# A change to a kernel

A Trainium2 kernel in raw Bass. Each change is traced through the code before it is run; then its result is given, and at the end why.

## The inputs

From the reference program:

~~~python
kernel_name = 'mk_lm_tower_d1_tok_ids768_r4_3c4454'
~~~

The reference program's inputs, by name, type and shape:

~~~text
x: int32 [2, 2048]
L0_tok_color_W: float32 [4, 64]
L0_tok_shape_W: float32 [4, 64]
L0_tok_quantity_W: float32 [4, 64]
L0_tok_special_W: float32 [6, 192]
L0_attn_norm1_w: float32 [192]
L0_attn_in_proj_w: float32 [192, 920]
L0_attn_conv_w: float32 [512, 4]
L0_attn_conv_b: float32 [512]
L0_attn_dt_bias: float32 [24]
L0_attn_A_log: float32 [24]
L0_attn_D: float32 [24]
L0_attn_out_proj_w: float32 [384, 192]
L0_attn_norm2_w: float32 [192]
L0_attn_w_gate: float32 [192, 768]
L0_attn_w_up: float32 [192, 768]
L0_attn_w_down: float32 [768, 192]
L0_ffn_gate_weight: float32 [8, 192]
L0_ffn_gate_bias: float32 [8]
L0_ffn_w1: float32 [8, 128, 192]
L0_ffn_w2: float32 [8, 192, 128]
L0_ffn_w3: float32 [8, 128, 192]
L0_ffn_sw1: float32 [128, 192]
L0_ffn_sw2: float32 [192, 128]
L0_ffn_sw3: float32 [128, 192]
~~~

## The kernel

This version passes the check below. Parts that the changes do not touch are left out, as marked.

~~~python
from contextlib import ExitStack
import concourse.bass as bass
from concourse import mybir
ALU = mybir.AluOpType
ACT = mybir.ActivationFunctionType
AX_X = mybir.AxisListType.X
F32 = mybir.dt.float32
F16 = mybir.dt.float16
BF16 = mybir.dt.bfloat16
I32 = mybir.dt.int32
NB = 2
L = 2048
Q = 128
NC = L // Q
D = 192
DH, DT = 128, D - 128
V = 70
DI = 384
NH, HD = 24, 16
NS = 64
KC = 4
NM = (DI + 2 * NS) // 128
# ... lines 23 to 26 left out
HG = 4
DT_AT = 64
NQ = NH // HG
KT = DI // 128
ZD = DI + NH
# ... lines 32 to 39 left out
assert sorted(h for unit in UNITS for h in unit) == list(range(NH)) and len(UNITS) == NQ
# ... lines 41 to 51 left out
def later(c):
    return not (isinstance(c, int) and c == 0)
# ... lines 54 to 63 left out
def program(nc, tokens, position, vocab_ids, table, weights, norms, conv_w, conv_b, shared_rows, d_skip, w_out, w_down,
            w2, identity, lower_ones, head_rows, pair_rows, spread_rows, out):
    with ExitStack() as ctx:
# ... lines 67 to 92 left out
        wo = sb("wo", [128, DI // 128, D])
# ... lines 94 to 143 left out
        xw = sb("xw", [128, NB, DI])
# ... lines 145 to 148 left out
        state = sb("state", [128, NB, DI])
# ... lines 150 to 195 left out
        bank = [ctx.enter_context(nc.psum_tensor(f"bank{i}", [128, 512], F32)) for i in range(8)]
        p_pair = bank[0:2]
        p_out = bank[2:4]
        p_misc, p_d0, p_d1, p_y = bank[4:8]
        p_d = (p_d0, p_d1)
        in_first, in_small, in_w, in_late = sem("in_first"), sem("in_small"), sem("in_w"), sem("in_late")
# ... lines 202 to 209 left out
        pre_v, front_v, back_v, pre_p, front_p, back_p, back_a = (sem(n) for n in (
            "pre_v", "front_v", "back_v", "pre_p", "front_p", "back_p", "back_a"))
# ... lines 212 to 215 left out
        dx_ready, dn_ready, de_ready, dl_ready, pab_ready = (sem(n) for n in (
            "dx_ready", "dn_ready", "de_ready", "dl_ready", "pab_ready"))
# ... lines 218 to 224 left out
        xt_done = [sem(f"xt_done{b}") for b in range(NB)]
        lj_high, lj_ready = sem("lj_high"), sem("lj_ready")
        xd_ready = [sem(f"xd_ready{b}") for b in range(NB)]
        xk_ready = sem("xk_ready")
        ri_in, sums_out = sem("ri_in"), sem("sums_out")
        NR = NB * NQ
        d_done = sem("d_done")
        e_ready = sem("e_ready")
        m_ready = sem("m_ready")
        yq_done = sem("yq_done")
        xw_ready = [sem(f"xw_ready{b}") for b in range(NB)]
        yi_done = [sem(f"yi_done{b}") for b in range(NB)]
        t1_ready = [sem(f"t1_ready{b}") for b in range(NB)]
        t1_sum = [sem(f"t1_sum{b}") for b in range(NB)]
        sn_done = [sem(f"sn_done{b}") for b in range(NB)]
        s_decayed = [sem(f"s_decayed{b}") for b in range(NB)]
        s_ready = [sem(f"s_ready{b}") for b in range(NB)]
        y_sum = [sem(f"y_sum{b}") for b in range(NB)]
        y_ready = [sem(f"y_ready{b}") for b in range(NB)]
        m_out, hm_ready, rm_ready, vn_ready, vt_done = (sem(n) for n in (
            "m_out", "hm_ready", "rm_ready", "vn_ready", "vt_done"))
        v_hi_ready, v_hi_tail, v_lo_ready, v_lo_tail = (sem(n) for n in (
            "v_hi_ready", "v_hi_tail", "v_lo_ready", "v_lo_tail"))
        gu_done, sg_ready, gt_ready = sem("gu_done"), sem("sg_ready"), sem("gt_ready")
        mlp_done, h1_ready, stat2_ready, r2_ready, xn_ready, xnt_done = (sem(n) for n in (
            "mlp_done", "h1_ready", "stat2_ready", "r2_ready", "xn_ready", "xnt_done"))
        x_hi_ready, x_hi_tail, x_lo_ready, x_lo_tail = (sem(n) for n in (
# ... lines 252 to 258 stand in the diff
        decay_p, xs_first, out_sum = sem("decay_p"), sem("xs_first"), sem("out_sum")
        tap_ready = [sem(f"tap_ready{i}") for i in range(2)]
        zs_ready = [sem(f"zs_ready{i}") for i in range(2)]
        out_written = sem("out_written")
        def settle(eng):
            eng.sem_inc(passed, 1)
        block = ctx.enter_context(nc.Block())
        def run(eng, body):
            body(0, None, None)
            body(1, 0, None)
            body(2, 1, 0)
            with eng.Fori(1, NC - 2) as i:
                body(i + 2, i + 1, i)
            body(None, NC - 1, NC - 2)
            body(None, None, NC - 1)
        @block.sync
        def _(sp):
            def load_weights():
                part = slice(0, COL_G)
                sp.dma_start(w_raw[:, part], weights[0:DH, part]).then_inc(in_w, 16)
                sp.dma_start(wt_raw[0:DT, part], weights[DH:D, part]).then_inc(in_w, 16)
                sp.dma_start(wt_raw[DT:128, part], weights[DH:D, part]).then_inc(in_w, 16)
                sp.dma_start(nrm[:], norms).then_inc(in_w, 16)
            def load_small():
                small = [(cw_[:], conv_w), (cb_[:], conv_b), (shared[:], shared_rows.partition_broadcast(128)),
                         (dsk[:], d_skip), (spread, spread_rows.rearrange("r k f c -> r k (f c)")),
                         (hrows[:], head_rows), (pairs_of[64:128], pair_rows), (upper[:], lower_ones)]
                assert len(small) == N_SMALL
                for dst, src in small:
                    sp.dma_start(dst, src).then_inc(in_small, 16)
            def load(c):
                if later(c):
                    sp.wait_ge(onehot_ready, c)
                settle(sp)
                sp.dma_start(tok[:], tokens[:, bass.ds(c * Q, Q)].partition_broadcast(V)).then_inc(tokens_in, 16)
                if later(c):
                    sp.wait_ge(h0_ready, c)
                settle(sp)
                sp.dma_start(pos[:], position[bass.ds(c * Q, Q), :]).then_inc(position_in, 16)
            def sums_in_rows(c):
                if not later(c):
                    sp.wait_ge(setup_v, SETUP_V)
                sp.wait_ge(lj_ready, c + 1)
                settle(sp)
                sp.dma_start(sums.rearrange("b f r i -> r b f i"), lj[0:64]).then_inc(sums_out, 16)
                sp.wait_ge(sums_out, c * 16 + 16)
                settle(sp)
                if later(c):
                    sp.wait_ge(d_done, c * NR)
                settle(sp)
                for b in range(NB):
                    for f in range(2):
# ... lines 311 to 317 stand in the diff
                if later_chunk(p):
                    load(p)
                if p is not None:
                    sums_in_rows(p)
                if b is not None:
                    store(b)
            def later_chunk(p):
                return p is not None and later(p)
            sp.dma_start(ids[:], vocab_ids).then_inc(in_first, 16)
            sp.dma_start(tab[:], table).then_inc(in_first, 16)
            load(0)
            sp.dma_start(idf[:], identity).then_inc(in_first, 16)
            load_weights()
            load_small()
            rest = slice(COL_G, COLS)
            sp.dma_start(w_raw[:, rest], weights[0:DH, rest]).then_inc(in_late, 16)
            sp.dma_start(wt_raw[0:DT, rest], weights[DH:D, rest]).then_inc(in_late, 16)
            sp.dma_start(wt_raw[DT:128, rest], weights[DH:D, rest]).then_inc(in_late, 16)
            sp.dma_start(wo[:], w_out).then_inc(in_late, 16)
            sp.dma_start(wd[:], w_down).then_inc(in_late, 16)
            sp.dma_start(w2t[:], w2).then_inc(in_late, 16)
            run(sp, body)
            sp.wait_ge(out_written, 16 * NC)
        @block.gpsimd
        def _(pool):
            pool.memset(mhalf[:], -0.5).then_inc(setup_p, 1)
            pool.memset(state[:], 0.0).then_inc(setup_p, 1)
            pool.memset(xr[:, :, :, 0:KC - 1], 0.0).then_inc(setup_p, 1)
# ... lines 346 to 389 left out
            def gate(c, b):
# ... lines 391 to 393 left out
                pool.tensor_tensor(y[:, b], y[:, b], zs[:, :, b, :], ALU.mult).then_inc(y_ready[b], 1)
            def mixed(c):
                pool.wait_ge(back_a, c * 2 + 2)
                settle(pool)
                pool.tensor_scalar(vv[:], ss[:], 1.0 / D, 1e-6, ALU.mult, ALU.add).then_inc(back_p, 1)
                pool.wait_ge(back_p, c + 1)
                pool.tensor_tensor(rm[:], vv[:], mhalf[:], ALU.pow).then_inc(rm_ready, 1)
# ... lines 401 to 430 left out
            def experts(c, p):
                for e in range(NP):
                    pool.wait_ge(weighed, c * NP + e + 1)
# ... lines 434 to 439 left out
                    else:
                        pool.wait_ge(acc_done, c * NP + e)
# ... lines 442 to 447 left out
            def body(p, f, b):
                if f is not None:
                    weighted_x(f, 0)
                if b is not None:
                    mixed(b)
# ... lines 453 to 474 left out
        def _(act):
# ... lines 476 to 480 left out
            def setup_rest():
                act.wait_ge(in_late, 96)
# ... lines 483 to 510 left out
            def gates(c, i):
                t = (slice(0, 2), slice(2, KT))[i]
                act.wait_ge(z_done[i], c + 1)
                if later(c):
                    act.wait_ge(y_ready[1], c)
# ... lines 516 to 554 left out
            def operands(c):
                act.wait_ge(cum_done, c + 1)
                if later(c):
                    act.wait_ge(d_done, c * NR)
                    act.wait_ge(sums_out, c * 16)
                for f in range(2):
                    ins = act.copy(lj[0:32, :, f, :], p_misc[32 * f:32 * (f + 1), 0:NB * Q].rearrange("p (b i) -> p b i", b=NB))
                ins.then_inc(lj_high, 1)
            def decays(c):
                act.wait_ge(lj_ready, c + 1)
                if later(c):
                    act.wait_ge(s_decayed[1], c)
                    act.wait_ge(xw_ready[1], c)
                act.activation(ends[:], p_misc[:, 256:256 + 2 * NB * NH].rearrange("p (k b h) -> p k b h", k=2, b=NB),
                               ACT.Exp, scale=-1.0).then_inc(eend_ready, 1)
                for i, t in ((0, slice(0, 2)), (1, slice(2, KT))):
                    act.wait_ge(cumx_done[i], c + 1)
                    if later(c):
                        act.wait_ge(t1_ready[1], c)
                    act.activation(ecx[:, t], p_d[i][:, 0:(t.stop - t.start) * NB * Q]
                                   .rearrange("p (k b t) -> p k b t", b=NB, t=Q), ACT.Exp, scale=-1.0)\
                        .then_inc(ecx_ready[i], 1)
            def scan(c, b, between):
                for q in range(NQ):
                    if q in between:
                        between[q]()
                    r = b * NQ + q
                    act.wait_ge(d_done, c * NR + r + 1)
                    if later(c) or r - NER + 1 > 0:
                        act.wait_ge(m_ready, c * NR + r - NER + 1)
                    act.activation(er[:, r % NER], p_d[r % 2][:].rearrange("p (h i) -> p h i", h=HG), ACT.Exp)\
                        .then_inc(e_ready, 1)
            def mixed(c):
                act.wait_ge(m_out, c + 1)
                if later(c):
                    act.wait_ge(rm_ready, c)
                for b in range(NB):
                    if later(c):
                        act.wait_ge(back_a, c * 2)
                    act.activation(junk[:, b, :], p_out[0][:, b * D:(b + 1) * D], ACT.Square, accum_out=ss[:, b:b + 1])\
                        .then_inc(back_a, 1)
            def mixed_norm(c):
                act.wait_ge(rm_ready, c + 1)
                if later(c):
                    act.wait_ge(vt_done, c)
                for b in range(NB):
                    ins = act.activation(vn[:, b, :], p_out[0][:, b * D:(b + 1) * D], ACT.Copy, scale=rm[:, b:b + 1])
                ins.then_inc(vn_ready, 1)
            def swiglu(c, p):
                for f in range(NF):
                    act.wait_ge(gu_done, c * NF + f + 1)
                    if f >= 2:
                        act.wait_ge(gt_ready, c * NF + f - 1)
                    else:
                        if later(c):
                            act.wait_ge(hh_ready, c * NX)
                    act.activation(sg[:, f % 2, :], p_pair[f % 2][:, 0:NB * Q], ACT.Silu).then_inc(sg_ready, 1)
                    if f == 4 and p is not None:
                        pre_split(p)
            def route(c):
                act.wait_ge(router_done, c + 1)
                if later(c):
                    act.wait_ge(cw_ready, c)
                act.activation(th[:], p_out[0][:, 0:NB * NE].rearrange("p (b e) -> p b e", b=NB), ACT.Tanh, scale=0.5)\
                    .then_inc(th_ready, 1)
            def pre_split(c):
                split(c, ut_done, p_misc, u_h, (z_done[0], 1), u_hi_ready, u_hi_tail)
            def weigh(c, e):
                act.wait_ge(ex_done, c * NX + e + 1)
                if e >= NWT:
                    act.wait_ge(acc_done, c * NP + e - NWT + 1)
                elif later(c):
                    act.wait_ge(acc_done, c * NP)
                p = p_out[(e + 1) % 2]
                if e == 0:
                    act.copy(wt_out[:, 0], p[:, 0:NB * D].rearrange("p (b d) -> p b d", b=NB)).then_inc(weighed, 1)
                    return
                if e == 1:
                    act.wait_ge(cw_ready, c + 1)
                for b in range(NB):
                    ins = act.activation(wt_out[:, e % NWT, b], p[:, b * D:(b + 1) * D], ACT.Copy,
                                         scale=cw[:, b, e - 1:e])
                ins.then_inc(weighed, 1)
            def experts(c, p):
                for e in range(NX):
                    act.wait_ge(h13_done, c * NX + e + 1)
                    if e >= 2:
                        act.wait_ge(hh_ready, c * NX + e - 1)
                    else:
                        act.wait_ge(gt_ready, c * NF + NF - 1 + e)
# ... lines 645 to 651 stand in the diff
                            gates(p, 1)
                            gates(p, 0)
                        if e == 2:
                            convolved_first(p)
                        if e == 3:
                            operands(p)
                        if e == 5:
                            convolved_rest(p)
                        if e == 7:
                            b_on_tokens(p)
                        if e == 8:
                            decays(p)
            def split_v(b):
                split(b, vt_done, p_out[1], v_h, (gu_done, NF), v_hi_ready, v_hi_tail)
            def split_x(b):
# ... lines 667 to 673 stand in the diff
                if b is not None:
                    split_v(b)
                    act.activation(warm[:], mhalf[:, 0:1], ACT.Silu)
                if f is not None:
                    skipped_x(f)
                if b is not None:
                    swiglu(b, p)
                elif p is not None:
                    if f is not None:
                        setup_rest()
                    pre_split(p)
                if f is not None:
                    scan(f, 1, {})
                if b is not None:
                    if p is not None:
                        softplus(p)
                    split_x(b)
                if p is not None:
                    convolved_in(p)
                if b is not None:
                    experts(b, p)
                elif p is not None:
                    gates(p, 1)
                    gates(p, 0)
                    convolved_first(p)
                    softplus(p)
                    operands(p)
                    convolved_rest(p)
                    b_on_tokens(p)
# ... lines 703 to 705 left out
        def _(ve):
# ... lines 707 to 746 left out
            def setup_rest(part):
                ve.wait_ge(in_late, 96)
# ... lines 749 to 814 left out
            def steps_dt(c):
# ... lines 816 to 818 left out
                ve.tensor_tensor(dx[:], p_out[0][:, DT_AT:DT_AT + NB * NH].rearrange("p (b h) -> p b h", b=NB),
                                 dtb.unsqueeze(1).to_broadcast([128, NB, NH]), ALU.add).then_inc(dx_ready, 1)
                ve.wait_ge(dx_ready, c + 1)
# ... lines 822 to 827 left out
            def operands(c):
                ve.wait_ge(lj_high, c + 1)
                if later(c):
                    ve.wait_ge(d_done, c * NR)
# ... lines 832 to 836 left out
            def scaled_x(c, b):
                ve.wait_ge(xt_done[b], c + 1)
                ve.wait_ge(pab_ready, c + 1)
                if later(c):
                    ve.wait_ge(xw_ready[b], c)
                    ve.wait_ge(yq_done, c * NR)
                blocks = xd[:, b].rearrange("p (g o) (s d) -> p g (o s) d", o=2, s=2)[:, :, 0:4:3, :]
                ve.tensor_tensor(blocks, p_d[b][:, 0:DI].rearrange("p (g o d) -> p g o d", o=2, d=HD),
                                 dt_[:, b, :].rearrange("p (g o) -> p g o", o=2).unsqueeze(3)
                                 .to_broadcast([128, NH // 2, 2, HD]), ALU.mult).then_inc(xd_ready[b], 1)
            def scan(c, b, between):
                for q in range(NQ):
                    r = b * NQ + q
                    ve.wait_ge(e_ready, c * NR + r + 1)
                    if q == 0:
                        ve.wait_ge(gm_ready, c + 1)
                    if later(c) or r - NER + 1 > 0:
                        ve.wait_ge(yq_done, c * NR + r - NER + 1)
                    ve.scalar_tensor_tensor(mr[:, r % NER], er[:, r % NER], 1.0,
                                            gm[:, b, :].unsqueeze(1).to_broadcast([128, HG, Q]), ALU.min, ALU.mult)\
                        .then_inc(m_ready, 1)
                    if q in between:
                        between[q]()
                    if q == (2, 5)[b]:
                        ve.wait_ge(yi_done[b], c + 1)
                        ve.wait_ge(ecx_ready[0], c + 1)
                        ve.wait_ge(ecx_ready[1], c + 1)
                        if later(c):
                            ve.wait_ge(y_sum[b], c)
                        ve.tensor_tensor(t1[:, b], p_misc[:, 0:DI].rearrange("p (k i) -> p k i", k=KT), ecx[:, :, b, :],
                                         ALU.mult).then_inc(t1_ready[b], 1)
            def scanned(c, b):
                ve.wait_ge(t1_sum[b], c + 1)
                ve.wait_ge(yq_done, c * NR + (b + 1) * NQ)
                if later(c):
                    ve.wait_ge(m_out, c)
                ve.tensor_tensor(y[:, b], p_y[:, 0:DI].rearrange("p (k i) -> p k i", k=KT), t1[:, b], ALU.add)\
                    .then_inc(y_sum[b], 1)
            def new_state(c, b):
                ve.wait_ge(sn_done[b], c + 1)
                ve.wait_ge(s_decayed[b], c + 1)
                ve.tensor_tensor(state[NS:128, b, :], state[NS:128, b, :], p_misc[NS:128, 0:DI], ALU.add).then_inc(s_ready[b], 1)
            def mixed(c):
                ve.wait_ge(vn_ready, c + 1)
                ve.wait_ge(h0_copied, c + 1)
                if later(c):
                    ve.wait_ge(h1_ready, c)
                ve.tensor_tensor(hm[:], p_out[0][:, 0:NB * D].rearrange("p (b d) -> p b d", b=NB), h0[:], ALU.add)\
                    .then_inc(hm_ready, 1)
            def swiglu(c, p):
                for t in range(NF):
                    ve.wait_ge(sg_ready, c * NF + t + 1)
                    if t == 0:
                        if later(c):
                            ve.wait_ge(mlp_done, c)
                    ve.tensor_tensor(gt[:, t, :], sg[:, t % 2, :], p_pair[t % 2][:, NB * Q:2 * NB * Q], ALU.mult)\
                        .then_inc(gt_ready, 1)
                    if p is not None:
                        if t == 1:
                            pre_norm(p)
                        if t == 2:
                            pre_apply(p)
                        if t == 4:
                            pre_split(p)
            def second_input(c):
                back_steps.start()
                ve.wait_ge(mlp_done, c + 1)
                if later(c):
                    ve.wait_ge(acc_done, c * NP)
                ve.tensor_tensor(h1[:], p_out[0][:, 0:NB * D].rearrange("p (b d) -> p b d", b=NB), hm[:], ALU.add)\
# ... lines 907 to 961 left out
                ve.wait_ge(back_v, back_steps.next(c))
                ve.tensor_scalar(g_on[:], g_rank[:].unsqueeze(3).to_broadcast([128, NB, NG, GE]), 1.5, None,
                                 ALU.is_lt).then_inc(back_v, 1)
                back_steps.next(c)
            def route_experts(c, p):
                ranks(c, sv[:], NE, before8, e_gt, e_ge, None, None)
            def route_weights(c):
                on = g_on[:].rearrange("p b g j -> p b (g j)")
                ve.tensor_tensor(e_gt[:], e_gt[:], on.unsqueeze(2).to_broadcast([128, NB, NE, NE]), ALU.mult).then_inc(back_v, 1)
                ve.tensor_tensor(g_sc[:], on, sc[:], ALU.mult).then_inc(back_v, 1)
                back_steps.next(c)
                back_steps.next(c)
                ve.wait_ge(back_v, back_steps.reached(c))
                ve.reduce_sum(e_rank[:], e_gt[:], AX_X).then_inc(back_v, 1)
                ve.wait_ge(back_v, back_steps.next(c))
                ve.scalar_tensor_tensor(e_w[:], e_rank[:], 1.5, g_sc[:], ALU.is_lt, ALU.mult).then_inc(back_v, 1)
                back_steps.next(c)
                ve.wait_ge(back_v, back_steps.reached(c))
                ve.reduce_sum(e_sum[:], e_w[:], AX_X).then_inc(back_v, 1)
                ve.wait_ge(back_v, back_steps.next(c))
                ve.tensor_scalar(e_sum1[:], e_sum[:], 1e-6, None, ALU.add).then_inc(back_v, 1)
                back_steps.next(c)
                ve.wait_ge(back_v, back_steps.reached(c))
                ve.reciprocal(e_inv[:], e_sum1[:]).then_inc(back_v, 1)
                ve.wait_ge(back_v, back_steps.next(c))
                ve.tensor_tensor(cw[:], e_w[:], e_inv[:].unsqueeze(2).to_broadcast([128, NB, NE]), ALU.mult)\
                    .then_inc(cw_ready, 1)
# ... lines 989 to 994 stand in the diff
                    else:
                        if later(c):
                            ve.wait_ge(ex_done, c * NX)
                    ve.tensor_tensor(hh[:, e % NHH, :], sg[:, e % 2, :], p_pair[e % 2][:, NB * Q:2 * NB * Q], ALU.mult)\
                        .then_inc(hh_ready, 1)
                    if e == 0:
                        route_scores(c)
                        route_groups(c, p)
                    if e == 1:
                        route_experts(c, p)
                    if e == 2:
                        route_weights(c)
                    if p is not None:
                        if e == 3:
                            for k in range(1, KC):
                                convolve_tap(p, NM - 1, k)
                        if e == 4:
                            operands(p)
                        if e == 6:
                            scaled_x(p, 0)
# ... lines 1015 to 1028 stand in the diff
                ins.then_inc(out_sum, 1)
            def split_v(b):
                split(b, v_hi_ready, v_hi_tail, p_out[1], v_h, v_l, v_lo_ready, v_lo_tail)
            def split_x(b):
                split(b, x_hi_ready, x_hi_tail, p_out[1], x_h, x_l, x_lo_ready, x_lo_tail)
            def body(p, f, b):
                def mixed_and_tokens():
                    if p is not None:
                        pre_onehot(p)
                    mixed(b)
                if f is not None:
                    scan(f, 0, {} if b is None else {3: mixed_and_tokens})
                elif b is not None:
                    mixed(b)
                if b is not None:
                    split_v(b)
                else:
                    pre_onehot(p)
                if f is not None:
                    new_state(f, 0)
                    scanned(f, 0)
                if b is not None:
                    swiglu(b, p)
                else:
                    pre_norm(p)
                    pre_apply(p)
                    if not later(p):
                        setup_first()
                    pre_split(p)
                if f is not None:
                    scan(f, 1, {} if b is None else {1: lambda: norm2(b), 3: lambda: norm2_apply(b),
# ... lines 1060 to 1099 left out
        def _(pe):
            def split_products(out_, cols, hi, lo, toks, weights_first):
                parts = ((w_hi[:, cols], hi[:, 0, toks]), (wt_hi[:, cols], hi[:, 1, toks]), (w_hi[:, cols], lo[:, toks]),
                         (w_lo[:, cols], hi[:, 0, toks]), (wt_lo[:, cols], hi[:, 1, toks]))
                for i, (w, x) in enumerate(parts):
                    a, b = (w, x) if weights_first else (x, w)
                    ins = pe.matmul(out_, a, b, start=(i == 0), stop=(i == len(parts) - 1))
# ... lines 1107 to 1128 left out
            def project_dt(c, b):
# ... lines 1130 to 1136 left out
                if later(c):
                    pe.wait_ge(dx_ready, c)
# ... lines 1139 to 1141 left out
                for i in range(NB):
                    ins = split_products(p_out[0][:, DT_AT + i * NH:DT_AT + (i + 1) * NH], slice(DI, ZD), u_h, u_l,
                                         slice(i * Q, (i + 1) * Q), False)
                ins.then_inc(dt_done, 1)
            def project_in_x(c):
# ... lines 1147 to 1150 left out
                if later(c):
                    pe.wait_ge(e_ready, c * NR)
# ... lines 1153 to 1211 left out
                for k, halves in enumerate(((0,), (0, 1), (1,))):
                    for f in halves:
                        ins = pe.matmul(p_d[k // 2][:, k % 2 * NB * Q:(k % 2 + 1) * NB * Q], spread16[:, k, f, :],
                                        lj[:, :, f, :], start=(f == halves[0]), stop=(f == halves[-1]))
                    if k >= 1:
                        ins.then_inc(cumx_done[k - 1], 1)
            def exponents(c, r):
                b, q = divmod(r, NQ)
                f = q // (NQ // 2)
                if r == 0 and not later(c):
                    pe.wait_ge(setup_v, SETUP_V)
                if r == 0:
                    pe.wait_ge(ri_in, c * 64 + 64)
                if r < 2:
                    pe.wait_ge(ecx_ready[r], c + 1)
                else:
                    pe.wait_ge(e_ready, c * NR + r - 1)
                heads, step = unit_heads(q)
                of = slice(heads[0] - f * HF, heads[-1] - f * HF + 1, step)
                pe.matmul(p_d[r % 2][:].rearrange("p (h i) -> p h i", h=HG), lj[:, b, f, :], ri[:, b, f, of, :],
                          start=True, stop=True).then_inc(d_done, 1)
            def scan(c, b, between, p=None):
                if b == 0:
                    pe.wait_ge(eend_ready, c + 1)
                    pe.wait_ge(gm_ready, c + 1)
                    pe.wait_ge(bt_ready, c + 1)
                else:
# ... lines 1239 to 1245 stand in the diff
                        pe.wait_ge(m_ready, c * NR + r + 1)
                        heads, _ = unit_heads(q)
                        for h in UNITS[q]:
                            row = h * HD % 128 // 32 * 32
                            k = h * HD // 128
                            ins = pe.matmul(p_y[row:row + 32, k * Q:(k + 1) * Q], xd[:, b, h, :],
                                            mr[:, r % NER, heads.index(h), :], start=(h % 2 == 0), stop=(h % 2 == 1))
                        ins.then_inc(yq_done, 1)
                    if first == 0:
                        state_read(c, b, p)
                    if first + 1 in between:
                        between[first + 1]()
            def state_read(c, b, p):
                if p is not None:
                    pe.wait_ge(u_lo_ready, p + 1)
                    pe.wait_ge(u_lo_tail, p + 1)
                if b == 1:
                    pe.wait_ge(s_ready[0], c + 1)
                if later(c):
                    pe.wait_ge(s_ready[b], c)
                settle(pe)
                for k in range(KT):
                    ins = pe.matmul(p_misc[:, k * Q:(k + 1) * Q], state[:, b, k * 128:(k + 1) * 128], xs[:, KT, b, :],
                                    start=True, stop=True)
                ins.then_inc(yi_done[b], 1)
            def state_share(c, b):
                pe.wait_ge(xw_ready[b], c + 1)
# ... lines 1273 to 1295 stand in the diff
                    pe.wait_ge(w_rest_hi, 4)
                    pe.wait_ge(w_rest_lo, 4)
                pe.wait_ge(v_hi_ready, c + 1)
                pe.wait_ge(v_hi_tail, c + 1)
                pe.wait_ge(v_lo_ready, c + 1)
                pe.wait_ge(v_lo_tail, c + 1)
                pe.wait_ge(hm_ready, c + 1)
                def down(f):
                    pe.wait_ge(gt_ready, c * NF + f + 1)
                    for b in range(NB):
                        ins = pe.matmul(p_out[0][:, b * D:(b + 1) * D], gt[:, f, b * Q:(b + 1) * Q], wd[:, f, :],
                                        start=(f == 0 and b == 0), stop=(f == NF - 1), skip_group_check=True)
                    if f == NF - 1:
                        ins.then_inc(mlp_done, 1)
                for f in range(NF):
                    if f >= 2:
                        pe.wait_ge(gt_ready, c * NF + f - 1)
                    else:
                        if later(c):
                            pe.wait_ge(hh_ready, c * NX)
                    o = p_pair[f % 2]
                    split_products(o[:, 0:NB * Q], slice(COL_G + f * 128, COL_G + (f + 1) * 128), v_h, v_l,
                                   slice(0, NB * Q), True)
                    split_products(o[:, NB * Q:2 * NB * Q], slice(COL_U + f * 128, COL_U + (f + 1) * 128), v_h, v_l,
                                   slice(0, NB * Q), True).then_inc(gu_done, 1)
                    if f == 0 and p is not None:
                        pre_embed(p)
                    if f == 4 and p is not None:
                        pre_turn(p)
                    if f >= 2:
                        down(f - 2)
                down(NF - 2)
                down(NF - 1)
            def turn_x(c):
                pe.wait_ge(xn_ready, c + 1)
                transpose_channels(p_out[1], xn, xnt_done)
            def experts(c, p):
                pe.wait_ge(x_hi_ready, c + 1)
                pe.wait_ge(x_hi_tail, c + 1)
                pe.wait_ge(x_lo_ready, c + 1)
                pe.wait_ge(x_lo_tail, c + 1)
                pe.wait_ge(h1_ready, c + 1)
                settle(pe)
                if p is not None:
                    pe.wait_ge(dx_ready, p + 1)
                for b in range(NB):
                    ins = split_products(p_out[0][:, b * NE:(b + 1) * NE], slice(COL_R, COLS), x_h, x_l,
                                         slice(b * Q, (b + 1) * Q), False)
                ins.then_inc(router_done, 1)
                def down(e):
                    pe.wait_ge(hh_ready, c * NX + e + 1)
# ... lines 1347 to 1353 stand in the diff
                    ins.then_inc(ex_done, 1)
                for e in range(NX):
                    if e >= 2:
                        pe.wait_ge(hh_ready, c * NX + e - 1)
                    else:
                        pe.wait_ge(gt_ready, c * NF + NF - 1 + e)
                    o, col = p_pair[e % 2], COL_E + e * 2 * NI
                    split_products(o[:, 0:NB * Q], slice(col, col + NI), x_h, x_l, slice(0, NB * Q), True)
                    split_products(o[:, NB * Q:2 * NB * Q], slice(col + NI, col + 2 * NI), x_h, x_l,
                                   slice(0, NB * Q), True).then_inc(h13_done, 1)
                    if e >= 2:
                        down(e - 2)
                    if p is not None:
                        if e == 0:
                            project_in_z(p)
                        if e == 2:
                            running_sums(p)
                        if e == 6:
                            scan_operands(p)
                        if e == 7:
                            sums_on_channels(p)
# ... lines 1375 to 1385 stand in the diff
                    turn_v(b)
                if f is not None:
                    state_share(f, 0)
                if b is not None:
                    swiglu(b, p)
                else:
                    pre_embed(p)
                    pre_turn(p)
                def tokens_steps_and_turn():
                    if p is not None:
                        project_dt(p, b)
                    turn_x(b)
                if f is not None:
                    scan(f, 1, {} if b is None else {3: tokens_steps_and_turn}, p)
                elif b is not None:
                    turn_x(b)
                if p is not None:
                    if b is None:
                        project_dt(p, None)
                    project_in_x(p)
                if f is not None:
                    state_share(f, 1)
                if b is not None:
                    experts(b, p)
                elif p is not None:
                    project_in_z(p)
                    running_sums(p)
# ... lines 1413 to 1419 left out
def kernel(x, L0_tok_color_W, L0_tok_shape_W, L0_tok_quantity_W, L0_tok_special_W, L0_attn_norm1_w,
# ... lines 1421 to 1435 left out
    for channel in range(DI):
# ... lines 1437 to 1447 left out
    z, xbc, dt = np.split(np.asarray(L0_attn_in_proj_w), [DI, 2 * DI + 2 * NS], axis=1)
# ... lines 1449 to 1453 left out
    arrays = {
# ... lines 1455 to 1462 left out
        "w_out": np.transpose(np.reshape(L0_attn_out_proj_w, (DI // 128, 128, D)), (1, 0, 2)),
# ... lines 1464 to 1477 left out
~~~

## The check

Each version is built for the chip and then run in the instruction-level simulator with its race detector on. The run must end, and the outputs must be finite and agree with the reference within bounds. A version can fail by a data race, a semaphore race, a deadlock, NaN or inf, wrong values, a read of memory that it has not written, or a refusal by the build. The simulator fills memory that was never written with NaN and refuses most reads of bytes that still belong to an earlier tile.

## Change 1, to the kernel above

~~~diff
--- before.py
+++ after.py
@@ -252,7 +252,8 @@
             "x_hi_ready", "x_hi_tail", "x_lo_ready", "x_lo_tail"))
         router_done, th_ready, cw_ready = sem("router_done"), sem("th_ready"), sem("cw_ready")
         NX = NE + 1
-        NP = NX - 2
+        NP = NX - 4
+        ND = NX - NP
         h13_done, sx_ready, hh_ready, ex_done, acc_done = (sem(n) for n in (
             "h13_done", "sx_ready", "hh_ready", "ex_done", "acc_done"))
         weighed, dt_done = sem("weighed"), sem("dt_done")
@@ -311,7 +312,7 @@
                         sp.dma_start(ri[HF:HF + 4, b, f, :, :],
                                      sums[b, f].rearrange("(g r) i -> g r i", g=4)[:, 0:HF, :]).then_inc(ri_in, 16)
             def store(c):
-                sp.wait_ge(out_sum, c * 2 + 2)
+                sp.wait_ge(out_sum, c * ND + ND)
                 settle(sp)
                 sp.dma_start(out[:, bass.ds(c * Q, Q), :].rearrange("b t d -> t b d"), acc[:]).then_inc(out_written, 16)
             def body(p, f, b):
@@ -645,7 +646,7 @@
                     act.activation(sg[:, e % 2, :], p_pair[e % 2][:, 0:NB * Q], ACT.Silu).then_inc(sx_ready, 1)
                     if e == 0:
                         route(c)
-                    for out_ in {2: (0,), 8: (5, 6)}.get(e, (e - 3,) if e > 3 else ()):
+                    for out_ in {2: (0,), 8: ()}.get(e, (e - 3,) if e > 3 else ()):
                         weigh(c, out_)
                     if p is not None:
                         if e == 1:
@@ -667,7 +668,7 @@
                 split(b, xnt_done, p_out[1], x_h, (h13_done, NX), x_hi_ready, x_hi_tail)
             def body(p, f, b):
                 if f is not None:
-                    scan(f, 0, {} if b is None else {2: lambda: mixed(b), 4: lambda: mixed_norm(b)})
+                    scan(f, 0, {} if b is None else {3: lambda: mixed(b), 4: lambda: mixed_norm(b)})
                 elif b is not None:
                     mixed(b)
                     mixed_norm(b)
@@ -989,6 +990,8 @@
                 assert back_steps.n == BACK_V, back_steps.n
             def experts(c, p):
                 for e in range(NX):
+                    if e == NX - 1:
+                        weighed_sum(c, NP)
                     ve.wait_ge(sx_ready, c * NX + e + 1)
                     if e >= NHH:
                         ve.wait_ge(ex_done, c * NX + e - NHH + 1)
@@ -1015,14 +1018,14 @@
                             scaled_x(p, 1)
                         if e == 7:
                             masked_g(p)
-                for e in range(NP, NX):
+                for e in range(NP + 1, NX):
                     weighed_sum(c, e)
             def weighed_sum(c, e):
                 ve.wait_ge(ex_done, c * NX + e + 1)
                 if e == NP:
                     ve.wait_ge(acc_done, c * NP + NP)
                 else:
-                    ve.wait_ge(out_sum, c * 2 + e - NP)
+                    ve.wait_ge(out_sum, c * ND + e - NP)
                 for b in range(NB):
                     ins = ve.scalar_tensor_tensor(acc[:, b], p_out[(e + 1) % 2][:, b * D:(b + 1) * D], cw[:, b, e - 1:e],
                                                   acc[:, b], ALU.mult, ALU.add)
@@ -1239,7 +1242,7 @@
                     pe.wait_ge(y_sum[0], c + 1)
                 for first in range(0, NQ, 2):
                     for q in (first, first + 1):
-                        if b * NQ + q + 2 < NR:
+                        if 3 < b * NQ + q + 2 < NR:
                             exponents(c, b * NQ + q + 2)
                     for q in (first, first + 1):
                         r = b * NQ + q
@@ -1273,23 +1276,23 @@
                 pe.wait_ge(t1_ready[b], c + 1)
                 settle(pe)
                 pe.matmul(p_misc[:, 0:DI], bt[:, b, :], xw[:, b, :], start=True, stop=True).then_inc(sn_done[b], 1)
-            def project_out(c):
-                if not later(c):
-                    pe.wait_ge(in_late, 96)
-                    pe.wait_ge(dx_ready, 2)
-                pe.wait_ge(y_ready[0], c + 1)
-                pe.wait_ge(y_ready[1], c + 1)
-                if later(c):
-                    pe.wait_ge(out_sum, c * 2 - 1)
-                for b in range(NB):
-                    for k in range(DI // 128):
-                        ins = pe.matmul(p_out[0][:, b * D:(b + 1) * D], y[:, b, k, :], wo[:, k, :],
-                                        start=(k == 0), stop=(k == DI // 128 - 1))
-                ins.then_inc(m_out, 1)
+            def project_out(c, b):
+                if b == 0:
+                    if not later(c):
+                        pe.wait_ge(in_late, 96)
+                        pe.wait_ge(dx_ready, 2)
+                    if later(c):
+                        pe.wait_ge(out_sum, c * ND - 1)
+                pe.wait_ge(y_ready[b], c + 1)
+                for k in range(DI // 128):
+                    ins = pe.matmul(p_out[0][:, b * D:(b + 1) * D], y[:, b, k, :], wo[:, k, :],
+                                    start=(k == 0), stop=(k == DI // 128 - 1))
+                if b == NB - 1:
+                    ins.then_inc(m_out, 1)
             def turn_v(c):
                 pe.wait_ge(vn_ready, c + 1)
                 if later(c):
-                    pe.wait_ge(out_sum, c * 2)
+                    pe.wait_ge(out_sum, c * ND)
                 transpose_channels(p_out[1], vn, vt_done)
             def swiglu(c, p):
                 if not later(c):
@@ -1347,7 +1350,10 @@
                     if e == 1:
                         pe.wait_ge(th_ready, c + 1)
                     if e >= 2:
-                        pe.wait_ge(weighed, c * NP + e - 1)
+                        if e - 2 < NP:
+                            pe.wait_ge(weighed, c * NP + e - 1)
+                        else:
+                            pe.wait_ge(out_sum, c * ND + e - 1 - NP)
                     for b in range(NB):
                         ins = pe.matmul(p_out[(e + 1) % 2][:, b * D:(b + 1) * D], hh[:, e % NHH, b * Q:(b + 1) * Q],
                                         w2t[:, e, :], start=True, stop=True)
@@ -1375,11 +1381,17 @@
                 down(NX - 2)
                 down(NX - 1)
             def body(p, f, b):
-                if b is not None:
-                    project_out(b)
                 if f is not None:
                     exponents(f, 0)
                     exponents(f, 1)
+                if b is not None:
+                    project_out(b, 0)
+                if f is not None:
+                    exponents(f, 2)
+                if b is not None:
+                    project_out(b, 1)
+                if f is not None:
+                    exponents(f, 3)
                 if f is not None:
                     scan(f, 0, {} if b is None else {3: lambda: turn_v(b)})
                 elif b is not None:
~~~

### Trace

1. The diff, hunk by hunk:
   - `NP = NX - 4`, new `ND = NX - NP`. These feed the counts of `weighed`, `acc_done` and `out_sum`.
   - `store`: the `out_sum` target becomes `c * ND + ND`.
   - ScalarE `experts`: the weigh list at e = 8 is now empty.
   - ScalarE `body`: `mixed(b)` moves from q = 2 to q = 3.
   - VectorE `experts`: `weighed_sum(c, NP)` before e = NX-1, the rest after the loop. `out_sum` targets use ND.
   - TensorE `scan`: exponents with r of 3 or less are skipped.
   - `project_out` is split by b (p_out[0], `y_ready`, `m_out`); `turn_v` waits with ND.
   - `down(e)`: the wait is on `weighed` or on `out_sum`.
   - TensorE `body`: exponents 0 to 3 are interleaved with the two halves of `project_out`.

2. Constants. The dictionary key 8 and the old list `(5, 6)` with old NP = NX-2 give NX = 9, NE = 8, old NP = 7. Now NP = 5 and ND = 4. ScalarE weighs e=2:(0), e=4:1, e=5:2, e=6:3, e=7:4, e=8:none. That is five increments of `weighed`, equal to NP. GpSimd's loop `for e in range(NP)` waits for `weighed` at c*5+1 to c*5+5. VectorE handles 5 at e = 8, then `range(6, 9)` gives 6, 7, 8: four increments of `out_sum`, equal to ND. Each expert is added exactly once.

3. Does every overwrite of a p_out bank wait for the right reader? `down(e)` writes p_out[(e+1)%2], last filled by expert e-2.
   - e=2..6: `weighed >= c*5 + e - 1`; for e=6 this is 5, the increment of weigh(4). Matches.
   - e=7: `out_sum >= c*4 + 1`, given by weighed_sum(5), which read p_out[0]. Matches.
   - e=8: `out_sum >= c*4 + 2`, given by weighed_sum(6), which read p_out[1]. Matches.
   
   ScalarE and VectorE do not meet in one bank. weighed_sum(5) reads p_out[0] only after `acc_done` reaches c*5+5, which follows weigh(4) and, ahead of it on the FIFO ScalarE, weigh(3). weighed_sum(6) reads p_out[1] after ex_done 7, and down(6) had waited for weigh(4).

4. Can the new blocking wait in the middle of VectorE's loop close a cycle? Before e = 8 VectorE waits for `ex_done` c*9+6 and `acc_done` c*5+5. down(5) is issued at TensorE e=7 and needs hh_ready 6 and weighed 4; weigh(3) is at ScalarE e=6. weigh(4) is at ScalarE e=7 and needs ex_done 5, from down(4) at TensorE e=6. Neither needs hh(8). TensorE e=8 needs hh_ready 7, already given. down(7) needs hh_ready 8, from VectorE e=7, and out_sum 1, from the sum just placed. hh(8) is then made, with an ex_done wait of at most 9-NHH. Even with NHH = 2 that is 7, which down(6) supplies. No cycle in the printed lines.

5. GpSimd between its accumulations: lines 434 to 439 and 442 to 447 are left out, so any p work placed there by index e cannot be seen. Could it wait for something behind VectorE e=8? The printed VectorE p work ends at e == 7 (`masked_g(p)`), TensorE's at e = 7, and ScalarE's `decays(p)` at e = 8 needs h13_done 9 and hh_ready 7, both available. No printed work for p lies behind the new wait.

6. cw and acc. weighed_sum(5) reads `cw[:, b, 4:5]` and acc. cw was written by VectorE at e == 2. The Trainium skill (the VectorE page) warns that same-engine read-after-write is not safe without a wait. The chain cw_ready → weigh(1), which waits `cw_ready, c + 1` → weighed → acc_done → VectorE's wait closes it. acc is read after all five GpSimd additions. weighed_sum(6), (7), (8) wait for out_sum c*4+1, +2, +3, the preceding increments. The instruction keeps one PSUM input, so the operands remain legal.

7. Across chunks. `store` waits for c*4+4, all four sums. `project_out` writes p_out[0]; its last reader is weighed_sum(7) of the previous chunk, count (c-1)*4+3 = c*4-1, exactly the new wait. `turn_v` writes p_out[1], last read by expert 8, count c*4, as written. For c = 1 these are 3 and 4. wt_out slots: for e below NWT the wait is acc_done c*5, the whole previous chunk; otherwise c*5+e-NWT+1, the occupant of the same slot. `second_input` waits for acc_done c*NP, consistent. The c=0 `dx_ready, 2` wait is retained at b == 0, before the first write.

8. Splitting project_out. y[:, 0] is read after y_ready[0], y[:, 1] after y_ready[1]. m_out rises once, at b = 1, after the wait on both. VectorE's `scanned` of the next chunk waits for m_out before overwriting y. The bank holds two column ranges: the b=0 group is stopped before b=1 starts. The PSUM page says that first_mm clears bits and leaves data, so the finished half survives. exponents(f, 2) between them writes another bank.

9. Exponents moved forward. r=0: ri_in c*64+64 (four 16-count DMAs, issued after lj_ready) covers both ri and lj; ecx_ready[0] covers the last read of p_d[0]. r=1: ecx_ready[1]. r=2 waits for e_ready c*12+1, the read of p_d[0] for r=0; r=3 waits for +2, the read of p_d[1]. The waits they now precede, eend_ready, gm_ready and bt_ready, guard `p_misc`, `p_y` and `bt`, which exponents neither read nor write. Is any r done twice or lost? In scan b=0, q=0,1 give r=2,3, skipped; q=2 gives 4. In b=1, q=0 gives 8. d_done totals 12 per chunk.

10. Cycle through ScalarE? TensorE order: exp0, exp1, out(0), exp2 (needs e_ready 1), out(1) giving m_out, exp3 (needs e_ready 2). ScalarE: r=0, r=1, r=2 (needs d_done 3, and m_ready at most from r=0 or r=1), then mixed at q=3 (needs m_out). VectorE supplies m_ready for r=0 from e_ready, gm_ready and yq_done of the previous chunk or earlier. Had mixed stayed at q=2 it would also have been reachable. ScalarE r=3 needs d_done 4: exp3 follows out(1) and needs only e_ready 2. Closed.

11. Later: exponents(4) needs e_ready 3, exponents(5) needs e_ready 4, both issued before mixed_norm. turn_v after first=2 waits for vn_ready; ScalarE gives it at q=4 before its r=4 read. rm_ready comes from GpSimd, which waits for back_a c*2+2 after mixed. VectorE's r=3 product precedes its `between[3]`, so TensorE's m_ready 4 is met. y_ready of chunk b comes from gates whose TensorE inputs were issued in the preceding body or earlier, so out(0) and out(1) do not depend on the new chunk's scan beyond exp0 to exp2. The exact GpSimd position of gate is left out.

12. Tail bodies. body(None, NC-1, NC-2) runs the same interleave. In body(None, None, NC-1) both halves run consecutively. In body(1, 0, None) exponents 0 to 3 run consecutively, with r=2,3 held by e_ready, which ScalarE reaches in scan(f, 0).

13. Weighing. No printed line produces a fault. The riskiest new access is VectorE's early read of p_out[0] for expert 5 against down(7), closed by `pe.wait_ge(out_sum, c * ND + e - 1 - NP)`. The residual risk is hidden GpSimd work keyed to e of 5 or 6, or an unseen `out_sum` count. The forecast is that the version passes.

Verdict before the run: it passes the check (chance of passing: 85 in 100).

### Result

The version passed the check. It also gave the right result on a Trainium2 chip.

## Why change 1 passed

A near version failed with a data race:

~~~text
PsumBankConflict: PSUM bank conflict (core 0): Activation READ(bank2) and the earlier PE WRITE(bank2) both use PSUM bank 2, partitions 0-31, and nothing orders them: the earlier instruction is PE instruction #235 and engine Activation is only synchronized with PE instructions through #231.
Prior Instruction I-2984 :  PE Matmult out=[dt.float32@bank2_set+192:[[512, 128], [1, 192]]] in=[dt.float32@wo_set+384:[[576, 128], [1, 192]], dt.float32@y_set+640:[[768, 128], [1, 128]]] start_tensor_calc=False stop_tensor_calc=True tile_size=(128, 128) tile_position=(0, 0)  update:S[m_out]++1
[cut]
~~~

From that version to this one:

~~~diff
--- before.py
+++ after.py
@@ -586,8 +586,10 @@
                     act.activation(er[:, r % NER], p_d[r % 2][:].rearrange("p (h i) -> p h i", h=HG), ACT.Exp)\
                         .then_inc(e_ready, 1)
-            def mixed(c, b):
-                    act.wait_ge(m_out, c * NB + b + 1)
+            def mixed(c):
+                act.wait_ge(m_out, c + 1)
+                if later(c):
+                    act.wait_ge(rm_ready, c)
+                for b in range(NB):
                     if later(c):
-                        act.wait_ge(rm_ready, c)
                         act.wait_ge(back_a, c * 2)
                     act.activation(junk[:, b, :], p_out[0][:, b * D:(b + 1) * D], ACT.Square, accum_out=ss[:, b:b + 1])\
@@ -667,8 +669,7 @@
             def body(p, f, b):
                 if f is not None:
-                    scan(f, 0, {} if b is None else {2: lambda: mixed(b, 0), 3: lambda: mixed(b, 1), 4: lambda: mixed_norm(b)})
+                    scan(f, 0, {} if b is None else {3: lambda: mixed(b), 4: lambda: mixed_norm(b)})
                 elif b is not None:
-                    mixed(b, 0)
-                    mixed(b, 1)
+                    mixed(b)
                     mixed_norm(b)
                 if b is not None:
@@ -870,5 +871,5 @@
                 ve.wait_ge(yq_done, c * NR + (b + 1) * NQ)
                 if later(c):
-                    ve.wait_ge(m_out, c * NB)
+                    ve.wait_ge(m_out, c)
                 ve.tensor_tensor(y[:, b], p_y[:, 0:DI].rearrange("p (k i) -> p k i", k=KT), t1[:, b], ALU.add)\
                     .then_inc(y_sum[b], 1)
@@ -1287,5 +1288,6 @@
                     ins = pe.matmul(p_out[0][:, b * D:(b + 1) * D], y[:, b, k, :], wo[:, k, :],
                                     start=(k == 0), stop=(k == DI // 128 - 1))
-                ins.then_inc(m_out, 1)
+                if b == NB - 1:
+                    ins.then_inc(m_out, 1)
             def turn_v(c):
                 pe.wait_ge(vn_ready, c + 1)
~~~

The most fragile place is `project_out`, now issued in two halves with `exponents(f, 2)` between them. Both halves write `p_out[0]`, which is `bank[2]`: columns 0 to 191 for b = 0 and 192 to 383 for b = 1. ScalarE reads the same bank in `mixed`. The deciding rule, from the PSUM page of the Trainium skill, is that two engines must be kept apart by bank and quadrant; disjoint columns do not help.

Here `if b == NB - 1:` guards `ins.then_inc(m_out, 1)`, and ScalarE waits once, `act.wait_ge(m_out, c + 1)`, before either Square. The increment sits on the last matmul, and the PSUM page says matmuls complete in program order, so both halves are finished.

The near version incremented `m_out` after each half and let `mixed(b, 0)` start at count `c * NB + 1`. Its message shows just this: a PE write at `bank2_set+192`, carrying `S[m_out]++1`, is PE instruction #235, while Activation is synchronized only through #231. The +192 offset and the `y_set+640` operand mark the b = 1 half. The reading instruction is not printed; it is likely the Square of `mixed(b, 0)`.

The passing run and the chip run support the single signal. The near version on a chip: not run.

The trace in hindsight. The forecast was right. Step 8 comes closest to the deciding point: "m_out rises once, at b = 1". It uses this for the readiness and the reuse of y, treats the `has_written` bits apart from it, and never says that the single increment keeps ScalarE out of bank 2 during the b = 1 write. Step 13 ranks the read of expert 5 as riskiest instead. Steps 2, 3, 4, 7 and 9 recount correctly: NP = 5, ND = 4, four `out_sum` increments and 12 `d_done` per chunk. Steps 5, 11 and 13 leave GpSimd lines open; the pass settles that nothing there breaks this run under the check.

To carry over. When a PSUM producer is split into parts that share a bank, check that no other engine's read can be released by the first part's signal while a later part still writes that bank, even at other columns.
